# A change to a kernel

A Trainium2 kernel in Tile. Each change is traced through the code before it is run; then its result is given, and at the end why.

## The inputs

From the reference program:

~~~python
kernel_name = 'mk_gnn_preln_d2_gnn_r16_0e59d2'
~~~

The reference program's inputs, by name, type and shape:

~~~text
x: float32 [3125, 256]
src: int32 [103125]
dst: int32 [103125]
edge_type_8: int32 [103125]
L0_gnn_W0: float32 [8, 256, 256]
L0_gnn_b0: float32 [256]
L0_gnn_W1: float32 [8, 256, 256]
L0_gnn_b1: float32 [256]
L1_gnn_W_nb: float32 [256, 256]
L1_gnn_b_nb: float32 [256]
L1_gnn_W_self: float32 [256, 256]
L1_gnn_b_self: float32 [256]
~~~

## The kernel

This version passes the check below. Parts that the changes do not touch are left out, as marked.

~~~python
import math
from contextlib import ExitStack
import concourse.bass as bass
import concourse.tile as tile
from concourse import mybir
from concourse._compat import with_exitstack
F32 = mybir.dt.float32
FR = mybir.dt.float32r
BF = mybir.dt.bfloat16
I32 = mybir.dt.int32
I16 = mybir.dt.int16
AF = mybir.ActivationFunctionType
OP = mybir.AluOpType
AX = mybir.AxisListType
PSUM = bass.MemoryType.PSUM
DRAM = bass.MemoryType.DRAM
N = 3125
D = 256
R = 8
E = 103125
NT = 25
NP = NT * 128
NJ = 806
EP = NJ * 128
GN = 8
NG = (N + 1 + GN - 1) // GN
GC = 3
CAP = GC * 128
GW = NT * GN
EPS = 1e-5
ABOVE = 40.0
BELOW = 75.0
# ... lines 33 to 38 stand in the diff
    return 5.0 * math.sqrt(1e5 * max(q * (1.0 - q), 0.0)) / 33.0 + 4.0
def _chunk_range(j):
    e0, e1 = 128 * j, 128 * j + 127
    lo = e0 / 33.0 - _slack(e0 / E)
    hi = e1 / 33.0 + _slack(min(e1 / E, 1.0))
    return max(int(math.floor(lo)), 0), min(int(math.ceil(hi)), N)
def _windows():
    ws = []
    j = 0
    while j < NJ:
        lo = _chunk_range(j)[0]
        lo = min(lo, NP - 128)
        k = j
        cap = 128 if j < NJ - 64 else 12 if j < NJ - 36 else 6
        while k < min(NJ, j + cap) and _chunk_range(k)[1] <= lo + 127:
            k += 1
        hi = _chunk_range(k - 1)[1]
        ws.append((lo, hi, j, k))
        j = k
    return ws
WINDOWS = _windows()
def _start_range(g):
    c = 33.0 * GN * g
    q = min(c / E, 1.0)
    s = 5.0 * math.sqrt(1e5 * q * (1.0 - q)) + 64.0
    return max(int((c - s) // 128), 0), min(int((c + s) // 128) + 1, NJ)
@with_exitstack
def gnn_kernel(ctx: ExitStack, tc, x, src_c, dst_c, et_c, src_r, dst_r, base, W0, b0, W1, b1,
               WnT, bn, WsT, bs, out):
    nc = tc.nc
    cst = ctx.enter_context(tc.tile_pool(name="cst", bufs=1))
    dr = ctx.enter_context(tc.tile_pool(name="dr", bufs=1, space=DRAM))
    tab0 = dr.tile([N, R * D], F32, name="tab0")
    tab1 = dr.tile([N, R * D], F32, name="tab1")
    pairs = dr.tile([EP, 2], F32, name="pairs")
    adj = dr.tile([NT, 128, NT * 128], F32, name="adj")
# ... lines 75 to 82 stand in the diff
                   allow_small_or_imprecise_dtypes=True)
    dif = cst.tile([128, 384], F32, name="dif")
    nc.gpsimd.iota(dif, pattern=[[1, 384]], base=-128, channel_multiplier=-1,
                   allow_small_or_imprecise_dtypes=True)
    shf = cst.tile([128, 384], F32, name="shf")
    nc.vector.tensor_scalar(shf, dif, 0.0, None, op0=OP.is_equal)
    ident = shf[:, 128:256]
    eps = cst.tile([128, 1], F32, name="eps")
    nc.gpsimd.memset(eps, EPS)
    shift = cst.tile([128, 1], F32, name="shift")
    nc.gpsimd.memset(shift, SHIFT)
    ones = cst.tile([128, 128], F32, name="ones")
    nc.gpsimd.memset(ones, 1.0)
    idx = cst.tile([128, NJ], I32, name="idx")
    dcf = cst.tile([128, NJ], F32, name="dcf")
    dwf = cst.tile([128, NJ], F32, name="dwf")
    bad = cst.tile([1, 1], F32, name="bad")
    fi = cst.tile([1, 1], I32, name="fi")
    fi2 = cst.tile([1, 1], I32, name="fi2")
    nc.vector.memset(fi2, 0)
    def bcast(ap, n):
        return bass.AP(tensor=ap.tensor, offset=ap.offset, ap=[[0, 128], [1, n]])
    bt0 = cst.tile([128, 2, D], F32, name="bt0")
    bt1 = cst.tile([128, 2, D], F32, name="bt1")
    bsn = cst.tile([128, 2, D], F32, name="bsn")
    def split(pool, src, shape, tag):
        hi = pool.tile(shape, FR, name=tag + "h", tag=tag + "h")
        lo = pool.tile(shape, FR, name=tag + "l", tag=tag + "l")
# ... lines 111 to 129 stand in the diff
        mv = pool.tile([128, 2], F32, name="mv")
        nc.vector.bn_aggr(mv, st)
        rs = pool.tile([128, 1], F32, name="rs")
        nc.scalar.activation(rs, mv[:, 1:2], AF.Sqrt, bias=eps)
        nc.vector.reciprocal(rs, rs)
        nm = pool.tile([128, 1], F32, name="nm")
        nc.vector.tensor_scalar(nm, mv[:, 0:1], rs, -1.0, op0=OP.mult, op1=OP.mult)
        nc.scalar.activation(h, xt, AF.Relu, bias=nm, scale=rs)
    def weights(pool, W, eng, later=None):
        hi = pool.tile([128, 2, R * D], FR, name="Wh", tag="Wh")
        lo = pool.tile([128, 2, R * D], FR, name="Wl", tag="Wl")
        for q in range(4):
            raw = pool.tile([128, 2, 512], F32, name="raw", tag="raw", bufs=4)
            for k in range(2):
                eng.dma_start(raw[:, k, :].rearrange("p (r o) -> p r o", r=2),
                              W[2 * q:2 * q + 2, 128 * k:128 * k + 128, :].rearrange("r i o -> i r o"))
            def part(raw=raw, c=slice(512 * q, 512 * q + 512)):
                for k in range(2):
                    nc.scalar.copy(hi[:, k, c], raw[:, k, :])
                    nc.vector.tensor_tensor(lo[:, k, c], raw[:, k, :], hi[:, k, c], op=OP.subtract)
            if later is None:
                part()
            else:
                later.append(part)
        return hi, lo
    def weights_sn(pool):
        hi = pool.tile([128, 2, 2 * D], FR, name="Sh", tag="Sh")
        lo = pool.tile([128, 2, 2 * D], FR, name="Sl", tag="Sl")
# ... lines 158 to 160 left out
        rw = raw.rearrange("p k a o -> p k (a o)")
        nc.scalar.copy(hi, rw)
        nc.vector.tensor_tensor(lo, rw, hi, op=OP.subtract)
        return hi, lo
    def relation_rows(wk, rw, p_tp, p_T, h, W, bt, tab, t):
        hT = transposed(wk, p_tp, h)
        row = rw.tile([128, R * D], F32, name="row", tag="row")
        for q in range(R // 2):
            ps = p_T.tile([128, 512], F32, name="psT", tag="psT")
            products(ps, hT, W, 512 * q, 512 * q + 512)
            pre = rw.tile([128, 512], F32, name="pre", tag="pre")
            nc.vector.tensor_tensor(pre, ps, bt.rearrange("p k o -> p (k o)"), op=OP.add)
            nc.scalar.activation(row[:, 512 * q:512 * q + 512], pre, AF.Relu)
            if t == NT - 1:
                p = N - 128 * t
                nc.sync.dma_start(tab[128 * t:N, 512 * q:512 * q + 512], row[:p, 512 * q:512 * q + 512])
        if t < NT - 1:
            nc.sync.dma_start(tab[128 * t:128 * t + 128, :], row)
    def finish(wk, sm, p_tp, p_T, Wsn, t, agg):
        rows = slice(128 * t, 128 * t + 128)
        xt = wk.tile([128, D], F32, name="xt", tag="xt")
        nc.sync.dma_start(xt, x[rows, :])
        x1 = wk.tile([128, D], F32, name="x1", tag="x1")
        nc.vector.tensor_tensor(x1, agg, xt, op=OP.add)
        nc.sync.dma_start(x1d[rows, :], x1)
        h = wk.tile([128, D], F32, name="h", tag="h")
        layernorm_relu(sm, x1, h)
        nc.sync.dma_start(hd[rows, :], h)
        hT = transposed(wk, p_tp, h)
        ps = p_T.tile([128, 512], F32, name="psT", tag="psT")
        products(ps, hT, Wsn, 0, 512)
        sn = wk.tile([128, 2, D], F32, name="sn", tag="sn")
        nc.vector.tensor_tensor(sn, ps.rearrange("p (k o) -> p k o", k=2), bsn, op=OP.add)
        nc.sync.dma_start(sd[rows, :], sn[:, 0, :])
        nc.sync.dma_start(nbd[rows, :], sn[:, 1, :])
        return x1, h, sn[:, 0, :], sn[:, 1, :]
    starts = cst.tile([1, NG], I32, name="starts")
    with ExitStack() as es:
        w0 = es.enter_context(tc.tile_pool(name="w0", bufs=1))
        wk = es.enter_context(tc.tile_pool(name="wk0", bufs=3))
        sm = es.enter_context(tc.tile_pool(name="sm0", bufs=6))
        pp = es.enter_context(tc.tile_pool(name="prep", bufs=1))
        p_tp = es.enter_context(tc.tile_pool(name="p_tp0", bufs=2, space=PSUM))
        p_T = es.enter_context(tc.tile_pool(name="p_T0", bufs=4, space=PSUM))
        p_f = es.enter_context(tc.tile_pool(name="p_f", bufs=1, space=PSUM))
        def load_x(t):
            xt = wk.tile([128, D], F32, name="xt", tag="xt")
            nc.sync.dma_start(xt, x[128 * t:128 * t + 128, :])
            return xt
        def normalized(t):
            h = wk.tile([128, D], F32, name="h", tag="h")
            layernorm_relu(sm, load_x(t), h)
            return h
        ahead = [normalized(0)]
        W0s = weights(w0, W0, nc.sync)
# ... lines 216 to 218 left out
        for nm in ("d", "s", "e", "dr", "sr"):
            ints[nm] = pp.tile([128, NJ], I32, name="i" + nm)
        stb = pp.tile([1, NG], F32, name="stb")
        def load_edges():
            for nm, srcd in (("d", dst_c), ("s", src_c), ("e", et_c), ("dr", dst_r), ("sr", src_r)):
                nc.gpsimd.dma_start(ints[nm], srcd)
            nc.gpsimd.dma_start(stb, base)
            for bt, lb in ((bt1, (b1, b1)), (bsn, (bs, bn))):
                for k in range(2):
                    nc.gpsimd.dma_start(bt[:, k, :], bcast(lb[k], D))
        def window_offsets():
            nc.vector.tensor_copy(dcf, ints["d"])
            for lo, hi, j0, j1 in WINDOWS:
                nc.vector.tensor_scalar(dwf[:, j0:j1], dcf[:, j0:j1], float(lo), None, op0=OP.subtract)
        def gather_rows():
            nc.vector.scalar_tensor_tensor(idx, ints["s"], 8.0, ints["e"], op0=OP.mult, op1=OP.add)
        def window_test():
            mm = pp.tile([128, 2], F32, name="mm")
            nc.vector.tensor_reduce(mm[:, 0:1], dwf, AX.X, OP.max)
            nc.vector.tensor_reduce(mm[:, 1:2], dwf, AX.X, OP.min)
            nc.vector.tensor_scalar(mm[:, 1:2], mm[:, 1:2], -1.0, 127.0, op0=OP.mult, op1=OP.add)
            mx = pp.tile([128, 1], F32, name="mx")
            nc.vector.tensor_reduce(mx, mm, AX.X, OP.max)
            pm = p_f.tile([1, 128], F32, name="pm", tag="pf")
            nc.tensor.transpose(pm, mx, ident)
            fl = pp.tile([1, 1], F32, name="fl")
            nc.vector.tensor_reduce(fl, pm, AX.X, OP.max)
            nc.vector.tensor_scalar(fi, fl, 127.0, None, op0=OP.is_le)
        def edge_pairs():
            a2, c2 = ints["sr"], ints["dr"]
            pr = pp.tile([128, NJ, 2], F32, name="pr")
            t1 = pp.tile([128, NJ], F32, name="t1")
            t2 = pp.tile([128, NJ], F32, name="t2")
            def quotient(q, v, n):
                nc.vector.tensor_scalar(q, v, 1.0 / n, (n - 1) / (2.0 * n), op0=OP.mult, op1=OP.subtract)
                nc.vector.tensor_scalar(q, q, ROUND, ROUND, op0=OP.add, op1=OP.subtract)
            quotient(t1, a2, 128)
            nc.vector.scalar_tensor_tensor(pr[:, :, 1], t1, -128.0, a2, op0=OP.mult, op1=OP.add)
            quotient(t2, c2, GN)
            nc.vector.scalar_tensor_tensor(t2, t2, float(GW - GN), c2, op0=OP.mult, op1=OP.add)
            nc.vector.scalar_tensor_tensor(pr[:, :, 0], t1, float(GN), t2, op0=OP.mult, op1=OP.add)
            nc.sync.dma_start(pairs.rearrange("(p j) k -> p (j k)", p=128), pr.rearrange("p j k -> p (j k)"))
        cnt = pp.tile([128, NG], F32, name="cnt")
        scr = pp.tile([128, NJ], F32, name="scr")
        def group_counts(g0, g1):
            for g in range(g0, min(g1, NG)):
                j0, j1 = _start_range(g)
                nc.vector.tensor_scalar(scr[:, j0:j1], dcf[:, j0:j1], float(GN * g), None, op0=OP.is_lt,
                                        op1=OP.add, accum_out=cnt[:, g:g + 1])
        def group_starts():
            pc = p_f.tile([1, NG], F32, name="pc", tag="pf")
            nc.tensor.matmul(pc, ones[:, 0:1], cnt, start=True, stop=True)
            nc.vector.tensor_tensor(stb, stb, pc, op=OP.add)
            nc.vector.tensor_scalar(starts, stb, float(EP - CAP), 0.0, op0=OP.min, op1=OP.max)
        steps = {0: load_edges, 3: window_offsets, 4: window_test, 5: gather_rows, 6: edge_pairs, 20: group_starts}
        per_tile = -(-NG // 10)
        for i in range(10):
            steps[8 + i] = lambda i=i: group_counts(i * per_tile, (i + 1) * per_tile)
        for t in range(NT):
            h = ahead.pop(0) if ahead else normalized(t)
            relation_rows(wk, wk, p_tp, p_T, h, W0s, bt0, tab0, t)
            if t in steps:
# ... lines 281 to 295 stand in the diff
            p_w = lay.enter_context(tc.tile_pool(name="p_w", bufs=2, space=PSUM))
            p_c = lay.enter_context(tc.tile_pool(name="p_c", bufs=1, space=PSUM))
# ... lines 298 to 348 stand in the diff
                        g = state["f"]
                        state["f"] = g + 1
                        pg = ag.tile([128, GC, 2], F32, name="pg", tag="pg", bufs=8)
                        st = nc.sync.value_load(starts[0:1, g:g + 1], min_val=0, max_val=EP - CAP)
# ... lines 353 to 400 stand in the diff
            smax = big.tile([128, D], F32, name="smax")
# ... lines 402 to 457 stand in the diff
                    tabs[b] = [tbl.tile([128, max(BLOCKS), 512], FR, name=n, tag=n) for n in ("th", "tl")]
                th, tl = tabs[b]
                ex = ek.tile([128, 512], F32, name="ex", tag="ex")
# ... lines 461 to 478 stand in the diff
            r1 = ek.tile([128, 2], F32, name="r1", tag="r1")
            nc.vector.tensor_reduce(r1[:, 0:1], v, AX.XY, OP.max)
            nc.vector.tensor_reduce(r1[:, 1:2], acnt, AX.X, OP.add)
            pr1 = p_tp.tile([1, 2, 128], F32, name="pr1", tag="tp")
            nc.tensor.transpose(pr1[:, 0, :], r1[:, 0:1], ident)
            nc.tensor.transpose(pr1[:, 1, :], r1[:, 1:2], ident)
            f = ek.tile([1, 2], F32, name="f", tag="f")
            nc.vector.tensor_reduce(f[:, 0:1], pr1[:, 0, :], AX.X, OP.max)
            nc.vector.tensor_reduce(f[:, 1:2], pr1[:, 1, :], AX.X, OP.add)
# ... lines 488 to 513 stand in the diff
            ga = es.enter_context(tc.tile_pool(name="ga", bufs=1))
            sm = es.enter_context(tc.tile_pool(name="smg", bufs=4))
            p_g = es.enter_context(tc.tile_pool(name="p_g", bufs=2, space=PSUM))
            p_tp = es.enter_context(tc.tile_pool(name="p_tpg", bufs=1, space=PSUM))
            p_T = es.enter_context(tc.tile_pool(name="p_Tg", bufs=2, space=PSUM))
            W1s = weights(ga, W1, nc.scalar)
            Wsn = weights_sn(ga)
            def aggregate_any(tab):
                tv = tab.rearrange("n (r o) -> (n r) o", o=D)
                acc = ga.tile([128, NT, D], F32, name="accg", tag="accg")
                nc.vector.memset(acc, 0.0)
                with tc.For_i(0, NJ, 1) as j:
                    ix = gl.tile([128, 1], I32, name="ix", tag="ix")
                    nc.vector.tensor_copy(ix, idx[:, bass.ds(j, 1)])
                    dd = gl.tile([128, 1], F32, name="dd", tag="dd")
                    nc.vector.tensor_copy(dd, dcf[:, bass.ds(j, 1)])
# ... lines 530 to 533 left out
                    for t in range(NT):
                        dt_ = gl.tile([128, 1], F32, name="dt_", tag="dt_")
                        nc.vector.tensor_scalar(dt_, dd, float(128 * t), None, op0=OP.subtract)
                        oh = gl.tile([128, 128], F32, name="ohg", tag="ohg")
                        nc.vector.tensor_scalar(oh, iota, dt_, None, op0=OP.is_equal)
                        ps = p_g.tile([128, D], F32, name="psg", tag="psg")
                        nc.tensor.matmul(ps, oh, g, start=True, stop=True)
                        nc.vector.tensor_tensor(acc[:, t, :], acc[:, t, :], ps, op=OP.add)
                return acc
            acc = aggregate_any(tab0)
            for t in range(NT):
                relation_rows(gl, gl, p_tp, p_T, acc[:, t, :], W1s, bt1, tab1, t)
            acc = aggregate_any(tab1)
            for t in range(NT):
                finish(gl, sm, p_tp, p_T, Wsn, t, acc[:, t, :])
    fv2 = nc.values_load(fi2[0:1, 0:1], min_val=0, max_val=1)
    with tc.If(fv2 < 1):
        with ExitStack() as es:
            g1 = es.enter_context(tc.tile_pool(name="g1", bufs=1))
            g2 = es.enter_context(tc.tile_pool(name="g2", bufs=2))
            p_g = es.enter_context(tc.tile_pool(name="p_g1", bufs=4, space=PSUM))
            iots = g1.tile([128, NP], F32, name="iots")
            nc.gpsimd.iota(iots, pattern=[[1, NP]], base=0, channel_multiplier=0,
                           allow_small_or_imprecise_dtypes=True)
            scf = g1.tile([128, NJ], F32, name="scf")
            dgf = g1.tile([128, NJ], F32, name="dgf")
            for dst_f, src_d in ((scf, src_c), (dgf, dst_c)):
                raw = g1.tile([128, NJ], I32, name="rawi", tag="rawi")
                nc.sync.dma_start(raw, src_d)
                nc.vector.tensor_copy(dst_f, raw)
            A = g1.tile([128, NP], F32, name="A")
            nb = g1.tile([128, D], F32, name="nbg")
            mx = g1.tile([128, D], F32, name="mxg")
            den = g1.tile([128, D], F32, name="deng")
            num = g1.tile([128, D], F32, name="numg")
            RB = 25
            def rows(src_d, r, tag):
# ... lines 571 to 578 left out
            for t in range(NT):
                nc.vector.memset(A, 0.0)
                with tc.For_i(0, NJ, 1) as j:
# ... lines 582 to 584 left out
                    nc.vector.tensor_scalar(dc, dgf[:, bass.ds(j, 1)], float(128 * t), None, op0=OP.subtract)
                    od = g2.tile([128, 128], BF, name="od", tag="od")
                    nc.vector.tensor_scalar(od, iota, dc, None, op0=OP.is_equal)
                    os_ = g1.tile([128, NP], BF, name="os_", tag="os_")
                    nc.vector.tensor_scalar(os_, iots, sc, None, op0=OP.is_equal)
                    for c0 in range(0, NP, 512):
                        c1 = min(c0 + 512, NP)
                        ps = p_g.tile([128, 512], F32, name="psn", tag="psn")
# ... lines 593 to 625 left out
                x1 = g1.tile([128, D], F32, name="x1g", tag="x1g")
                nc.sync.dma_start(x1, x1d[128 * t:128 * t + 128, :])
                hh = g1.tile([128, D], F32, name="hhg", tag="hhg")
# ... lines 629 to 637 left out
def layout(x, src, dst, edge_type_8, L0_gnn_W0, L0_gnn_b0, L0_gnn_W1, L0_gnn_b1,
# ... lines 639 to 649 left out
    row = lambda v: v.reshape(128, NJ)
# ... lines 651 to 657 left out
def kernel(**inputs):
# ... lines 659 to 663 left out
    args = [nc.dram_tensor(f"in_{k}_dram", arrays[f"in_{k}_dram"].shape,
                           mybir.dt.from_np(arrays[f"in_{k}_dram"].dtype), kind="ExternalInput").ap()
            for k in _ORDER]
    args.append(nc.dram_tensor("out_0_dram", (NP, D), F32, kind="ExternalOutput").ap())
# ... lines 668 to 671 left out
~~~

## The check

Each version is built for the chip and then run in the instruction-level simulator with its race detector on. The run must end, and the outputs must be finite and agree with the reference within bounds. A version can fail by a data race, a semaphore race, a deadlock, NaN or inf, wrong values, a read of memory that it has not written, or a refusal by the build. The simulator fills memory that was never written with NaN and refuses most reads of bytes that still belong to an earlier tile. Tile gives a tile its slot at its first write; tiles of one tag take their slots in the order in which the code first writes them, while other ready work may be reordered; a deadlock over slots is found when the kernel is built.

## Change 1, to the kernel above

~~~diff
--- before.py
+++ after.py
@@ -33,6 +33,11 @@
 SHIFT = 10.0
 TINY = 1e-36
 ROUND = 12582912.0
+GB = 14
+OB = 10
+AHEAD = 5
+SLOT = 0.58
+TG = 3
 BLOCKS = [3, 3, 3, 3, 3, 3, 2, 2, 1, 2]
 BIG = 3.0e38
 def _slack(q):
@@ -75,8 +80,7 @@
     x1d = dr.tile([NP, D], F32, name="x1d")
     hd = dr.tile([NP, D], F32, name="hd")
     sd = dr.tile([NP, D], F32, name="sd")
-    xzd = dr.tile([NP, D], F32, name="xzd")
-    wd = dr.tile([NP, D], F32, name="wd")
+    xwd = dr.tile([NP, 2 * D], F32, name="xwd")
     nbd = dr.tile([NP, D], F32, name="nbd")
     iota = cst.tile([128, 128], F32, name="iota")
     nc.gpsimd.iota(iota, pattern=[[1, 128]], base=0, channel_multiplier=0,
@@ -111,19 +115,23 @@
         nc.scalar.copy(hi, src)
         nc.vector.tensor_tensor(lo, src, hi, op=OP.subtract)
         return hi, lo
-    def transposed(pool, psp, h):
+    def transposes(psp, h):
         pt = psp.tile([128, 2, 128], F32, name="pt", tag="tp")
         for k in range(2):
             nc.tensor.transpose(pt[:, k, :], h[:, 128 * k:128 * k + 128], ident)
-        return split(pool, pt, [128, 2, 128], "hT")
-    def products(ps, hT, W, c0, c1):
+        return pt
+    def transposed(pool, psp, h):
+        return split(pool, transposes(psp, h), [128, 2, 128], "hT")
+    def products_in(ps, hT, W, c0, c1):
         th, tl = hT
         wh, wl = W
-        ops = []
         for k in range(2):
-            ops += [(th, wh, k), (th, wl, k), (tl, wh, k)]
-        for i, (a, b, k) in enumerate(ops):
-            nc.tensor.matmul(ps, a[:, k, :], b[:, k, c0:c1], start=i == 0, stop=i == len(ops) - 1)
+            for i, (a, b) in enumerate(((th, wh), (th, wl), (tl, wh))):
+                nc.tensor.matmul(ps, a[:, k, :], b[:, k, c0:c1], start=k == 0 and i == 0, stop=k == 1 and i == 2)
+            yield 0.65
+    def products(ps, hT, W, c0, c1):
+        for _ in products_in(ps, hT, W, c0, c1):
+            pass
     def layernorm_relu(pool, xt, h):
         st = pool.tile([128, 6], F32, name="st")
         nc.vector.bn_stats(st, xt)
@@ -281,15 +289,18 @@
                 steps[t]()
     fv = nc.values_load(fi[0:1, 0:1], min_val=0, max_val=1)
     with tc.If(fv > 0) as cond:
-        fast = ExitStack()
-        with fast as fs:
+        with ExitStack() as fs:
+            fs.enter_context(tc.manual_schedule())
             per = fs.enter_context(tc.tile_pool(name="per", bufs=1))
             iotw = per.tile([128, GW], I16, name="iotw")
             nc.gpsimd.iota(iotw, pattern=[[1, GW]], base=0, channel_multiplier=0)
             acnt = per.tile([128, NG], F32, name="acnt")
             nodeg = per.tile([128, NT], F32, name="nodeg")
+            gbuf = [per.tile([128, D + 1], F32, name=f"g{i}") for i in range(GB)]
+            for g in gbuf:
+                nc.vector.memset(g[:, D:D + 1], 1.0)
             lay = fs.enter_context(ExitStack())
-            op_ = lay.enter_context(tc.tile_pool(name="oh", bufs=12))
+            op_ = lay.enter_context(tc.tile_pool(name="oh", bufs=OB))
             wv = lay.enter_context(tc.tile_pool(name="wv", bufs=10))
             wk = lay.enter_context(tc.tile_pool(name="wk", bufs=2))
             sm = lay.enter_context(tc.tile_pool(name="sm", bufs=4))
@@ -298,51 +309,78 @@
             p_tp = lay.enter_context(tc.tile_pool(name="p_tp", bufs=1, space=PSUM))
             p_T = lay.enter_context(tc.tile_pool(name="p_T", bufs=2, space=PSUM))
             p_a = lay.enter_context(tc.tile_pool(name="p_a", bufs=2, space=PSUM))
-            NB = 14
-            gbuf = []
-            for i in range(NB):
-                g = per.tile([128, D + 1], F32, name=f"g{i}")
-                nc.vector.memset(g[:, D:D + 1], 1.0)
-                gbuf.append(g)
-            def aggregate(tab, wid, done, tick):
+            urgent = []
+            later = []
+            clock = {"credit": 0.0}
+            def advance(queue):
+                for g in list(queue):
+                    try:
+                        clock["credit"] -= next(g)
+                    except StopIteration:
+                        queue.remove(g)
+            def tick():
+                clock["credit"] = min(clock["credit"] + SLOT, 2 * SLOT)
+                advance(urgent)
+                while later and clock["credit"] > 0:
+                    head = later[:1]
+                    advance(head)
+                    if not head:
+                        later.pop(0)
+            def drain(queue):
+                while queue:
+                    advance(queue)
+            def tile_sum(nxt, vals, wid):
+                use = [u for u in vals if WINDOWS[u][0] <= min(128 * nxt + 127, N) and WINDOWS[u][1] >= 128 * nxt]
+                pc = p_c.tile([128, D + 1], F32, name="pcm", tag="pcm")
+                for i, u in enumerate(use):
+                    d = WINDOWS[u][0] - 128 * nxt
+                    nc.tensor.matmul(pc[:, :wid], shf[:, 128 - d:256 - d], vals[u][:, :wid],
+                                     start=i == 0, stop=i == len(use) - 1)
+                return pc, 0.43 * len(use)
+            def aggregate(tab, wid, done, each):
                 tv = tab.rearrange("n (r o) -> (n r) o", o=D)
                 vals = {}
-                nxt = 0
+                last = [max(u for u, (l, h, _, _) in enumerate(WINDOWS) if l <= min(128 * t + 127, N) and h >= 128 * t)
+                        for t in range(NT)]
+                pws = {}
+                hot = {}
+                def one_hot(j):
+                    if j < NJ:
+                        hot[j] = op_.tile([128, 128], F32, name="oh", tag="oh")
+                        nc.vector.tensor_scalar(hot[j], iota, dwf[:, j:j + 1], None, op0=OP.is_equal)
+                def window(w, pw):
+                    yield 0
+                    vals[w] = wv.tile([128, D + 1], F32, name="wt", tag="wt")
+                    nc.scalar.copy(vals[w][:, :wid], pw[:, :wid])
+                    yield 0
+                    for t in range(NT):
+                        if last[t] == w:
+                            pc, c = tile_sum(t, vals, wid)
+                            yield c
+                            urgent.append(done(t, pc))
+                for j in range(AHEAD):
+                    one_hot(j)
                 for w, (lo, hi, j0, j1) in enumerate(WINDOWS):
                     pw = p_w.tile([128, D + 1], F32, name="pw", tag="pw")
                     for j in range(j0, j1):
-                        g = gbuf[j % NB]
+                        g = gbuf[j % GB]
                         nc.gpsimd.indirect_dma_start(
                             out=g[:, 0:D], out_offset=None, in_=tv,
                             in_offset=bass.IndirectOffsetOnAxis(ap=idx[:, j:j + 1], axis=0))
-                        oh = op_.tile([128, 128], F32, name="oh", tag="oh")
-                        nc.vector.tensor_scalar(oh, iota, dwf[:, j:j + 1], None, op0=OP.is_equal)
-                        nc.tensor.matmul(pw[:, :wid], oh, g[:, :wid], start=j == j0, stop=j == j1 - 1)
-                        tick(j)
-                    wt = wv.tile([128, D + 1], F32, name="wt", tag="wt")
-                    nc.scalar.copy(wt[:, :wid], pw[:, :wid])
-                    vals[w] = wt
-                    while nxt < NT:
-                        use = [u for u, (l, h, _, _) in enumerate(WINDOWS)
-                               if l <= min(128 * nxt + 127, N) and h >= 128 * nxt]
-                        if use[-1] > w:
-                            break
-                        pc = p_c.tile([128, D + 1], F32, name="pcm", tag="pcm")
-                        for i, u in enumerate(use):
-                            d = WINDOWS[u][0] - 128 * nxt
-                            nc.tensor.matmul(pc[:, :wid], shf[:, 128 - d:256 - d], vals[u][:, :wid],
-                                             start=i == 0, stop=i == len(use) - 1)
-                        done(nxt, pc)
-                        nxt += 1
+                        one_hot(j + AHEAD)
+                        nc.tensor.matmul(pw[:, :wid], hot.pop(j), g[:, :wid], start=j == j0, stop=j == j1 - 1)
+                        each(j)
+                        tick()
+                    urgent.append(window(w, pw))
+                drain(urgent)
             with ExitStack() as es:
                 w1 = es.enter_context(tc.tile_pool(name="w1", bufs=1))
                 rw = es.enter_context(tc.tile_pool(name="rw", bufs=2))
                 ab = es.enter_context(tc.tile_pool(name="ab", bufs=2))
-                ag = es.enter_context(tc.tile_pool(name="ag", bufs=4))
-                es.enter_context(tc.manual_schedule(engines={mybir.EngineType.SP}))
-                later = []
-                W1s = weights(w1, W1, nc.scalar, later)
-                state = {"g": 0, "f": 0, "at": None}
+                ag = es.enter_context(tc.tile_pool(name="ag", bufs=2 * GC))
+                parts = []
+                W1h, W1l = weights(w1, W1, nc.sync, parts)
+                state = {"f": 0, "at": {}}
                 fetched = {}
                 def fetch_pairs(n):
                     while state["f"] < min(n, NG):
@@ -353,48 +391,75 @@
                         nc.sync.dma_start(pg.rearrange("p c k -> p (c k)"),
                                           pairs[bass.ds(st, CAP), :].rearrange("(p c) k -> p (c k)", c=GC))
                         fetched[g] = pg
-                def adjacency_group():
-                    g = state["g"]
-                    state["g"] = g + 1
+                def adjacency_group(g):
                     t, q = divmod(g, 128 // GN)
                     if q == 0:
-                        state["at"] = ab.tile([128, NT, 128], FR, name="at", tag="at")
+                        at = ab.tile([128, NT, 128], FR, name="at", tag="at")
+                        state["at"][t] = at
                         if t == NT - 1:
-                            nc.vector.memset(state["at"].bitcast(F32), 0.0)
-                    at = state["at"]
-                    fetch_pairs(g + 6)
+                            c = GN * (NG - g)
+                            for u in range(NT):
+                                nc.gpsimd.memset(at[:, u, c:].bitcast(F32), 0.0)
+                    at = state["at"][t]
+                    fetch_pairs(g + 5)
                     pg = fetched.pop(g)
                     v = ag.tile([128, GC], F32, name="v", tag="v")
                     nc.vector.tensor_scalar(v, pg[:, :, 0], float(GW * g), None, op0=OP.subtract)
-                    ps = p_a.tile([128, GW], F32, name="psA", tag="psA")
+                    os_ = []
                     for c in range(GC):
                         ol = ag.tile([128, 128], BF, name="ol", tag="ol")
                         nc.vector.tensor_scalar(ol, iotw[:, 0:128], pg[:, c, 1:2], None, op0=OP.is_equal)
                         ov = ag.tile([128, GW], BF, name="ov", tag="ov")
                         nc.vector.tensor_scalar(ov, iotw, v[:, c:c + 1], None, op0=OP.is_equal)
+                        os_.append((ol, ov))
+                    yield 0
+                    ps = p_a.tile([128, GW], F32, name="psA", tag="psA")
+                    for c, (ol, ov) in enumerate(os_):
                         nc.tensor.matmul(ps, ol, ov, start=c == 0, stop=c == GC - 1)
+                    yield 0.27
                     nc.scalar.activation(at[:, :, GN * q:GN * q + GN], ps.rearrange("p (a b) -> p a b", b=GN),
                                          AF.Copy, accum_out=acnt[:, g:g + 1])
                     if q == 128 // GN - 1 or g == NG - 1:
                         for h in range(5):
+                            yield 0
                             nc.sync.dma_start(adj[t, :, 640 * h:640 * h + 640],
                                               at[:, 5 * h:5 * h + 5, :].rearrange("p a b -> p (a b)").bitcast(F32))
-                def tick_a(j):
-                    if later and j >= 12 and j % 6 == 0:
-                        later.pop(0)()
-                    while state["g"] < NG and state["g"] < NG * (j - 8) / (NJ - 60):
-                        adjacency_group()
+                def each_a(j):
+                    if parts and j >= 6 and j % 5 == 0:
+                        parts.pop(0)()
+                    while state["n"] < NG and state["n"] < NG * (j - 6) / (NJ - 40):
+                        urgent.append(adjacency_group(state["n"]))
+                        state["n"] += 1
+                state["n"] = 0
                 def after_a(t, pc):
                     h1 = wk.tile([128, D], F32, name="h", tag="h")
                     nc.scalar.copy(h1, pc[:, 0:D])
                     nc.vector.tensor_scalar(nodeg[:, t:t + 1], pc[:, D:D + 1], 0.0, None, op0=OP.is_equal)
-                    relation_rows(wk, rw, p_tp, p_T, h1, W1s, bt1, tab1, t)
-                aggregate(tab0, D + 1, after_a, tick_a)
-            fin = fs.enter_context(ExitStack())
-            big = fin.enter_context(tc.tile_pool(name="big", bufs=1))
-            tbl = fin.enter_context(tc.tile_pool(name="tbl", bufs=2))
-            ek = fin.enter_context(tc.tile_pool(name="ek", bufs=2))
-            aq = fin.enter_context(tc.tile_pool(name="aq", bufs=4))
+                    yield 0
+                    pt = transposes(p_tp, h1)
+                    yield 0.22
+                    hh, hl = split(wk, pt, [128, 2, 128], "hT")
+                    yield 0
+                    row = rw.tile([128, R * D], F32, name="row", tag="row")
+                    for q in range(R // 2):
+                        ps = p_T.tile([128, 512], F32, name="psT", tag="psT")
+                        yield from products_in(ps, (hh, hl), (W1h, W1l), 512 * q, 512 * q + 512)
+                        pre = rw.tile([128, 512], F32, name="pre", tag="pre")
+                        nc.vector.tensor_tensor(pre, ps, bt1.rearrange("p k o -> p (k o)"), op=OP.add)
+                        yield 0
+                        c = slice(512 * q, 512 * q + 512)
+                        nc.scalar.activation(row[:, c], pre, AF.Relu)
+                        if t == NT - 1:
+                            p = N - 128 * t
+                            nc.sync.dma_start(tab1[128 * t:N, c], row[:p, c])
+                    if t < NT - 1:
+                        yield 0
+                        nc.sync.dma_start(tab1[128 * t:128 * t + 128, :], row)
+                aggregate(tab0, D + 1, after_a, each_a)
+            big = fs.enter_context(tc.tile_pool(name="big", bufs=1))
+            tbl = fs.enter_context(tc.tile_pool(name="tbl", bufs=2))
+            ek = fs.enter_context(tc.tile_pool(name="ek", bufs=2))
+            aq = fs.enter_context(tc.tile_pool(name="aq", bufs=4))
             Wsn = weights_sn(big)
             acc = big.tile([128, NT, 512], F32, name="acc")
             M0 = big.tile([128, D], F32, name="M0")
@@ -402,56 +467,88 @@
             smin = big.tile([128, D], F32, name="smin")
             first = [sum(BLOCKS[:i]) for i in range(len(BLOCKS))]
             block_of = [i for i, n in enumerate(BLOCKS) for _ in range(n)]
+            final = len(BLOCKS) - 1
             tabs = {}
-            jobs = []
-            def reference_max(s):
-                pt = p_tp.tile([128, 2, 128], F32, name="pt", tag="tp")
-                for k in range(2):
-                    nc.tensor.transpose(pt[:, k, :], s[:, 128 * k:128 * k + 128], ident)
-                mcol = ek.tile([128, 2], F32, name="mcol", tag="mcol")
-                nc.vector.tensor_reduce(mcol, pt, AX.X, OP.max)
-                dg = ek.tile([128, D], F32, name="dg", tag="dg")
-                for k in range(2):
-                    nc.vector.tensor_scalar(dg[:, 128 * k:128 * k + 128], ident, mcol[:, k:k + 1], None, op0=OP.mult)
-                pM = p_c.tile([128, D], F32, name="pM", tag="pcm")
-                nc.tensor.matmul(pM, ones, dg, start=True, stop=True)
-                nc.scalar.copy(M0, pM)
-            def partial(b, t, po, fresh=True):
+            def partial(b, av, po, fresh):
                 th, tl = tabs[b]
                 n = BLOCKS[b]
-                a = aq.tile([128, max(BLOCKS), 128], FR, name="a", tag="a")
-                av = a[:, :n, :].rearrange("p a b -> p (a b)")
-                nc.sync.dma_start(av.bitcast(F32), adj[t, :, 128 * first[b]:128 * (first[b] + n)])
                 for u in range(n):
-                    nc.tensor.matmul(po, a[:, u, :], th[:, u, :], start=fresh and u == 0, stop=False)
-                    nc.tensor.matmul(po, a[:, u, :], tl[:, u, :], start=False, stop=u == n - 1)
-            def run_job():
-                b, t = jobs.pop(0)
-                po = p_a.tile([128, 512], F32, name="po", tag="psA")
-                partial(b, t, po)
-                if b == 0:
-                    nc.scalar.copy(acc[:, t, :], po)
-                else:
-                    nc.vector.tensor_tensor(acc[:, t, :], acc[:, t, :], po, op=OP.add)
+                    nc.tensor.matmul(po, av[:, u, :], th[:, u, :], start=fresh and u == 0, stop=False)
+                    nc.tensor.matmul(po, av[:, u, :], tl[:, u, :], start=False, stop=u == n - 1)
+                    yield 0.43
+            def jobs(b):
+                n = BLOCKS[b]
+                loaded = {}
+                def load(t):
+                    if t < NT:
+                        a = aq.tile([128, max(BLOCKS), 128], FR, name="a", tag="a")
+                        loaded[t] = a
+                        nc.sync.dma_start(a[:, :n, :].rearrange("p a b -> p (a b)").bitcast(F32),
+                                          adj[t, :, 128 * first[b]:128 * (first[b] + n)])
+                load(0)
+                load(1)
+                prev = None
+                for t in range(NT):
+                    load(t + 2)
+                    po = p_a.tile([128, 512], F32, name="po", tag="psA")
+                    yield from partial(b, loaded.pop(t), po, True)
+                    if b == 0:
+                        nc.scalar.copy(acc[:, t, :], po)
+                    else:
+                        nc.vector.tensor_tensor(acc[:, t, :], acc[:, t, :], po, op=OP.add)
             def after_b(t, pc):
-                x1, h, s, nb = finish(wk, sm, p_tp, p_T, Wsn, t, pc[:, 0:D])
-                xz = wk.tile([128, D], F32, name="xz", tag="xz")
-                nc.vector.scalar_tensor_tensor(xz, h, nodeg[:, t:t + 1], x1, op0=OP.mult, op1=OP.add)
-                nc.sync.dma_start(xzd[128 * t:128 * t + 128, :], xz)
+                rows = slice(128 * t, 128 * t + 128)
                 p = min(128, N - 128 * t)
+                xt = wk.tile([128, D], F32, name="xt", tag="xt")
+                nc.sync.dma_start(xt, x[rows, :])
+                yield 0
+                yield 0
+                x1 = wk.tile([128, D], F32, name="x1", tag="x1")
+                nc.vector.tensor_tensor(x1, pc[:, 0:D], xt, op=OP.add)
+                st = sm.tile([128, 6], F32, name="st")
+                nc.vector.bn_stats(st, x1)
+                mv = sm.tile([128, 2], F32, name="mv")
+                nc.vector.bn_aggr(mv, st)
+                yield 0
+                nc.sync.dma_start(x1d[rows, :], x1)
+                rs = sm.tile([128, 1], F32, name="rs")
+                nc.scalar.activation(rs, mv[:, 1:2], AF.Sqrt, bias=eps)
+                yield 0
+                nc.vector.reciprocal(rs, rs)
+                nm = sm.tile([128, 1], F32, name="nm")
+                nc.vector.tensor_scalar(nm, mv[:, 0:1], rs, -1.0, op0=OP.mult, op1=OP.mult)
+                yield 0
+                h = wk.tile([128, D], F32, name="h", tag="h")
+                nc.scalar.activation(h, x1, AF.Relu, bias=nm, scale=rs)
+                yield 0
+                nc.sync.dma_start(hd[rows, :], h)
+                pt = transposes(p_tp, h)
+                xw = wk.tile([128, 2, D], F32, name="xw", tag="xw")
+                nc.vector.scalar_tensor_tensor(xw[:, 0, :], h, nodeg[:, t:t + 1], x1, op0=OP.mult, op1=OP.add)
+                yield 0.22
+                hT = split(wk, pt, [128, 2, 128], "hT")
+                yield 0
+                ps = p_T.tile([128, 512], F32, name="psT", tag="psT")
+                yield from products_in(ps, hT, Wsn, 0, 512)
+                sn = wk.tile([128, 2, D], F32, name="sn", tag="sn")
+                nc.vector.tensor_tensor(sn, ps.rearrange("p (k o) -> p k o", k=2), bsn, op=OP.add)
+                s, nb = sn[:, 0, :], sn[:, 1, :]
+                yield 0
+                nc.sync.dma_start(sd[rows, :], s)
+                nc.sync.dma_start(nbd[rows, :], nb)
                 if t == 0:
-                    nc.vector.tensor_copy(smax, s)
-                    nc.vector.tensor_copy(smin, s)
-                    reference_max(s)
-                else:
-                    nc.vector.tensor_tensor(smax[:p], smax[:p], s[:p], op=OP.max)
-                    nc.vector.tensor_tensor(smin[:p], smin[:p], s[:p], op=OP.min)
-                wf = wk.tile([128, 2, D], F32, name="wf", tag="wf")
-                nc.vector.tensor_tensor(wf[:, 0, :], nb, M0, op=OP.add)
-                nc.vector.tensor_tensor(wf[:, 1, :], nb, M0, op=OP.add)
-                nc.vector.tensor_tensor(wf[:, 0, :], wf[:, 0, :], wf[:, 1, :], op=OP.subtract)
-                nc.scalar.activation(wf[:, 1, :], wf[:, 0, :], AF.Exp)
-                nc.sync.dma_start(wd[128 * t:128 * t + 128, :], wf[:, 1, :])
+                    pt = transposes(p_tp, s)
+                    mcol = ek.tile([128, 2], F32, name="mcol", tag="mcol")
+                    nc.vector.tensor_reduce(mcol, pt, AX.X, OP.max)
+                    dg = ek.tile([128, D], F32, name="dg", tag="ex")
+                    for k in range(2):
+                        nc.vector.tensor_scalar(dg[:, 128 * k:128 * k + 128], ident, mcol[:, k:k + 1], None, op0=OP.mult)
+                    yield 0
+                    pM = p_c.tile([128, D], F32, name="pM", tag="pcm")
+                    nc.tensor.matmul(pM, ones, dg, start=True, stop=True)
+                    yield 0.43
+                    nc.scalar.copy(M0, pM)
+                    yield 0
                 b = block_of[t]
                 i = t - first[b]
                 if i == 0:
@@ -461,18 +558,33 @@
                 nc.vector.tensor_tensor(ex[:, 0:D], s, M0, op=OP.subtract)
                 if p < 128:
                     nc.vector.tensor_scalar(ex[:, 0:D], ex[:, 0:D], ABOVE, None, op0=OP.min)
+                yield 0
                 nc.scalar.activation(ex[:, 0:D], ex[:, 0:D], AF.Exp, bias=shift)
+                wf = wk.tile([128, 2, D], F32, name="wf", tag="wf")
+                nc.vector.tensor_tensor(wf[:, 0, :], nb, M0, op=OP.add)
+                nc.vector.tensor_tensor(wf[:, 1, :], nb, M0, op=OP.add)
+                nc.vector.tensor_tensor(wf[:, 0, :], wf[:, 0, :], wf[:, 1, :], op=OP.subtract)
+                yield 0
+                nc.scalar.activation(xw[:, 1, :], wf[:, 0, :], AF.Exp)
                 nc.vector.tensor_tensor(ex[:, D:], ex[:, 0:D], h, op=OP.mult)
+                yield 0
+                nc.sync.dma_start(xwd[rows, :], xw.rearrange("p k o -> p (k o)"))
                 nc.scalar.copy(th[:, i, :], ex)
+                yield 0
                 nc.vector.tensor_tensor(tl[:, i, :], ex, th[:, i, :], op=OP.subtract)
-                if i == BLOCKS[b] - 1 and b < len(BLOCKS) - 1:
-                    jobs.extend((b, u) for u in range(NT))
-            def tick_b(j):
-                if jobs and (j % 3 == 0 or j > 760):
-                    run_job()
-            aggregate(tab1, D, after_b, tick_b)
-            while jobs:
-                run_job()
+                if t == 0:
+                    nc.vector.tensor_copy(smax, s)
+                    nc.vector.tensor_copy(smin, s)
+                else:
+                    nc.vector.tensor_tensor(smax[:p], smax[:p], s[:p], op=OP.max)
+                    nc.vector.tensor_tensor(smin[:p], smin[:p], s[:p], op=OP.min)
+                yield 0
+                if i == BLOCKS[b] - 1 and b < final:
+                    later.append(jobs(b))
+            aggregate(tab1, D, after_b, lambda j: None)
+            while later:
+                for _ in later.pop(0):
+                    pass
             v = ek.tile([128, 2, D], F32, name="v2", tag="ex")
             nc.vector.scalar_tensor_tensor(v[:, 0, :], smax, ABOVE, M0, op0=OP.subtract, op1=OP.subtract)
             nc.vector.scalar_tensor_tensor(v[:, 1, :], M0, BELOW, smin, op0=OP.subtract, op1=OP.subtract)
@@ -488,26 +600,38 @@
             nc.vector.tensor_scalar(f[:, 0:1], f[:, 0:1], 0.0, None, op0=OP.is_le)
             nc.vector.tensor_scalar(f[:, 1:2], f[:, 1:2], float(EP), None, op0=OP.is_equal)
             nc.vector.tensor_tensor(fi2, f[:, 0:1], f[:, 1:2], op=OP.mult)
-            b = len(BLOCKS) - 1
             tails = [(p_a, "psA"), (p_T, "psT"), (p_a, "psA"), (p_T, "psT"), (p_w, "pw"), (p_w, "pw")]
+            nf = BLOCKS[final]
+            pend = []
+            def finish_tile(t, num, den, xz):
+                nc.gpsimd.tensor_tensor(num, num, den, op=OP.mult)
+                nc.gpsimd.tensor_tensor(num, num, xz, op=OP.add)
+                nc.sync.dma_start(out[128 * t:128 * t + 128, :], num)
             for t in range(NT):
-                xz = ek.tile([128, D], F32, name="xzo", tag="xzo", bufs=3)
-                nc.sync.dma_start(xz, xzd[128 * t:128 * t + 128, :])
-                w = ek.tile([128, D], F32, name="w", tag="w", bufs=3)
-                nc.scalar.dma_start(w, wd[128 * t:128 * t + 128, :])
+                if t % TG == 0:
+                    n = min(TG, NT - t)
+                    a = aq.tile([128, TG, nf, 128], FR, name="af", tag="af", bufs=2)
+                    nc.sync.dma_start(a[:, :n].rearrange("p t a b -> p t (a b)").bitcast(F32),
+                                      adj[t:t + n, :, 128 * first[final]:128 * NT].rearrange("t p c -> p t c"))
+                    xws = aq.tile([128, TG, 2, D], F32, name="xws", tag="xws", bufs=2)
+                    nc.sync.dma_start(xws[:, :n].rearrange("p t k o -> p t (k o)"),
+                                      xwd[128 * t:128 * (t + n), :].rearrange("(t p) c -> p t c", p=128))
+                xz, w = xws[:, t % TG, 0, :], xws[:, t % TG, 1, :]
                 pool, tag = tails[t % len(tails)]
                 po = pool.tile([128, 512], F32, name="po", tag=tag)
                 nc.tensor.matmul(po, ident, acc[:, t, :], start=True, stop=False)
-                partial(b, t, po, False)
-                num = ek.tile([128, D], F32, name="num", tag="num", bufs=3)
+                for _ in partial(final, a[:, t % TG], po, False):
+                    pass
+                num = ek.tile([128, D], F32, name="num", tag="num", bufs=4)
                 nc.scalar.copy(num, po[:, D:])
-                den = ek.tile([128, D], F32, name="den", tag="den", bufs=3)
+                den = ek.tile([128, D], F32, name="den", tag="den", bufs=4)
                 nc.vector.scalar_tensor_tensor(den, po[:, 0:D], TINY, w, op0=OP.max, op1=OP.mult)
                 nc.vector.reciprocal(den, den)
                 nc.gpsimd.tensor_tensor(num, num, w, op=OP.mult)
-                nc.gpsimd.tensor_tensor(num, num, den, op=OP.mult)
-                nc.gpsimd.tensor_tensor(num, num, xz, op=OP.add)
-                nc.sync.dma_start(out[128 * t:128 * t + 128, :], num)
+                if pend:
+                    finish_tile(*pend.pop())
+                pend.append((t, num, den, xz))
+            finish_tile(*pend.pop())
     with cond.Else():
         with ExitStack() as es:
             gl = es.enter_context(tc.tile_pool(name="gl", bufs=2))
~~~

### Trace

1. Hunks in order.
 - Constants `GB`, `OB`, `AHEAD`, `SLOT = 0.58`, `TG`.
 - DRAM: `xzd` and `wd` become one `xwd` of [3200, 512].
 - `transposed`/`products` split; `products_in` is a generator.
 - `tc.manual_schedule()` now has no engine list; formerly it named SP, in the first pass only. `gbuf` moves up; tag `oh` goes from 12 to 10 slots.
 - `urgent`/`later` generator queues, `tick`, `drain`; `aggregate` rewritten (tags `pw`, `pcm`, `wt`, `oh`).
 - Adjacency groups become generators (tags `at`, `pg`, `v`, `ol`, `ov`, `psA`); `after_a` is a generator.
 - `jobs(b)` a generator over `tabs[b]` (tags `th`, `tl`, `tbl` bufs=2); `after_b` a generator.
 - Tail: batched `af`/`xws` loads, delayed `finish_tile` on GpSimd.

2. PSUM: `p_w` 2, `p_c` 1, `p_tp` 1, `p_T` 2, `p_a` 2 gives 8 banks, what the Trainium skill's PSUM page allows. A `pcm` tile is 257 fp32, under the 512 of a bank. `finish_tile` on GpSimd touches `num`, `den`, `xz`, all SBUF; legal.

3. One-hots: five are made ahead, then `one_hot(j + AHEAD)` before the matmul pops `hot[j]`; six live at most, ten slots. From j=801 on `j < NJ` stops the making. `gbuf` column D is set to one before any matmul reads it. Closed.

4. `at` of tile 24: NG=391, g=384, c=8*7=56; columns 56..127 get the memset and groups 384..390 write 0..55. Every byte is written. `ol`/`ov` take three slots a group out of six, and their matmuls follow one tick later; groups start at about 391/766 per tick. Closed.

5. `xwd`: row block t gets both halves of `xw` in one DMA, read later as [p, t, c]. Last batch t=24, n=1: rows 3072..3199. `adj[t:t+n, :, 128*23:3200]` has 256 columns, equal to nf=2 blocks. In bounds.

6. Question: do all `th`/`tl` slots come free before the next first write? Tag `th` has two slots, so block b+2's first write needs the last read of block b by `jobs(b)`. Those reads are issued from `later`, at a pace set by `SLOT`; under the manual schedule that code order is the engines' order. Block 7 is tiles 20, 21; block 8 is tile 22; block 9 is tiles 23, 24. The pace at the end must be counted.

7. Windows near the end, from `_slack` and the caps, followed from j=0. Starts come out 0, 29, 54, 77, ... 663, 684, 705, 727, 750; then cap 12 gives 762, 774; cap 6 gives 780, 786, 792, 798, 804. Their `lo`: 684→2631, 705→2714, 727→2801, 750→2892, 762→2940, 774→2988, 780→about 3013, 786→about 3037, 792→3061, 798 and 804→3072 by the clamp.
 - `last[21]` needs lo<=2815: window 727, ending at j=749.
 - `last[22]` needs lo<=2943: window 762, ending at 773.
 - `last[23]` needs lo<=3071: window 792, ending at 797.
 - `last[24]`: window 804, ending at 805.

8. A window generator appended after tick e is idle at e+1, copies at e+2, sums at e+3, appends `done` at e+4; `done` first runs at e+5. `after_b` for t>0 has 16 yields (two, stats, sqrt, reciprocal, relu, transposes, split, two products, `sn`, subtract, exp, second exp, `th` copy, `tl`), so call 15 holds `nc.scalar.copy(th[:, i, :], ex)` and call 17 runs `later.append(jobs(b))`.
 - Tile 21 starts at 754, so `jobs(7)` is appended at tick 770.
 - Tile 23 starts at 802; ticks 802..805 give calls 1..4, the rest fall in `drain(urgent)`.

9. Work in `jobs(7)`: 25 tiles * 2 blocks * 0.43 = 21.5. Credit: at most 1.16 on hand at 770, then 35 ticks * 0.58 = 20.3. Urgent work in that span takes: tile 22's sum, four windows, 1.72; its transposes and products, 1.52; tile 23's sum, six windows (750 to 792), 2.58. That leaves about 15.6. So some 36 or 37 of 50 steps are issued by tick 805, near t=18 of 25. Does `drain` issue the rest? It calls `advance(queue)` on `urgent` alone; `while later:` comes only after `aggregate` returns. The remaining reads of block 7's tables therefore lie, in code order, behind the whole drain.

10. Earlier blocks, as a control: `jobs(6)` is appended near tick 704 and has 66 ticks, about 38 less some 6, for 21.5; it finishes before tile 22's `th` write at tick 792. Full blocks have about 99 ticks for 32.25. Those close; only the last reuse is short.

11. Does the shortfall close a cycle, or only stall ScalarE? Drain round d=1 is tile 23's call 5, so its `th` copy is in round 11. Window 804 idles in round 1, copies in 2, sums in 3, appends in 4; tile 24's call 1 is round 5, call 8 (`hT = split(...)`, a `nc.scalar.copy`) is round 12, and its products are in rounds 13 and 14.
 - ScalarE: tile 23's `th` copy of block 9 waits for block 7's slot; tile 24's `hT` copy stands behind it. The skill's PSUM page states that the ScalarE queue is strict FIFO.
 - TensorE: tile 24's `products_in` waits for that `hT`; the rest of `jobs(7)`, whose matmuls release the slot, stands behind those products. The skill's TensorE page gives matmuls in program order.
 The circle is `th` copy → end of `jobs(7)` → tile 24's products → `hT` copy → `th` copy. No line between them frees a slot.

12. Sensitivity: the deficit is about 6 of 21.5, so a window boundary off by one chunk (0.58) does not lift it. Data values play no part; windows and credits are constants of the build.

13. Remaining places: `wt` has ten slots and tile 24 needs only the newest windows; `pcm` is read at `after_b` call 3, before the next sum. The full SBUF sum cannot be formed from the printed lines.

14. Weighed: the slot cycle on `th` in the drain of the second pass is certain on the code order that `tc.manual_schedule()` imposes, and is met when the kernel is built. No race, NaN or bad value precedes it. The residual doubt is how strictly that schedule holds every engine to code order. The forecast is a deadlock over slots.

Verdict before the run: it deadlocks (chance of passing: 9 in 100).

### Result

The version deadlocked.

~~~text
DeadlockException: Deadlock detected!
Tile th_28816 (needed by I-28836, InstTensorCopy from kernel.py::572) is waiting for a slot of tag 'th' (without tag= or offset=, a tile's tag is its name) of pool 'tbl' (bufs=2); all of that tag's slots are held by th_27821, th_28576.
If the tiles on a line above must be live at the same time, raise bufs= for their tag or give some of them another tag.
  line 792, in kernel: with tile.TileContext(nc) as tc:
~~~

## Trying a fix

Steps 9 and 11 hold. `th_28816` is block 9's table, and its first write is `I-28836` at line 572. `th_27821` and `th_28576` are blocks 7 and 8 in the two `tbl` slots. The rest of `jobs(7)` must precede that write in code order.

~~~diff
--- before.py
+++ after.py
@@ -470,4 +470,5 @@
             final = len(BLOCKS) - 1
             tabs = {}
+            spent = set()
             def partial(b, av, po, fresh):
                 th, tl = tabs[b]
@@ -497,4 +498,5 @@
                     else:
                         nc.vector.tensor_tensor(acc[:, t, :], acc[:, t, :], po, op=OP.add)
+                spent.add(b)
             def after_b(t, pc):
                 rows = slice(128 * t, 128 * t + 128)
@@ -553,4 +555,7 @@
                 i = t - first[b]
                 if i == 0:
+                    while later and b > 1 and b - 2 not in spent:
+                        for _ in later.pop(0):
+                            pass
                     tabs[b] = [tbl.tile([128, max(BLOCKS), 512], FR, name=n, tag=n) for n in ("th", "tl")]
                 th, tl = tabs[b]
~~~

Before block b takes its tables, every read of block b-2 is now issued, so both `th` and `tl` have a free slot whatever the pace. The forced steps use only `a` (three of four slots live) and `psA`, which each tile releases in order; `later` is never mid-advance while `urgent` runs. For block 9, `jobs(8)` stays queued. The remaining risk is a second fault in the tail, or in SBUF space, that the deadlock hid. Chance of passing: 84 in 100.

The patched version passed the check.

The run confirms that issuing the rest of `jobs(b - 2)` before block b's tables clears the deadlock; the patched version was not run on a chip. The patch cures the fault and keeps the change. It gives up, where a job runs late, the spreading of its steps between other work, and those steps are not charged to `credit`. The same guard covers `tl`. The sentence that the rest of `jobs(7)` must precede that write in code order asks for more than the rule does: it is enough that no read of block 7's tables stands behind work that waits for that write, and the patch's placement is one way to ensure this. That the tables named are those of blocks 7, 8 and 9 is inferred from the trace's count.

## Why change 1 failed

A slot is handed on only after the last read of its previous tile, so under an imposed order that read must not stand on its engine behind work that waits, directly or through other engines, for the new tile's first write. The rule comes from the message and the code, with ScalarE's FIFO and in-order matmuls as in step 11. Before the change, the second pass had no manual schedule, and `tick_b` ran a whole job at every third gather, then at each one after 760.

On a chip. The build stops while the instructions are being ordered, so no program exists and nothing reaches a chip.

The trace in hindsight. The forecast was right. Steps 9 and 11 decided it. Step 8's count holds: for t>0 the printed `after_b` has 16 yields, so the `th` copy is in call 15 and the append in call 17. Step 7's window starts rest on a hand count not shown in full. The result settles step 14's doubt: the schedule holds engines tightly enough for the cycle. The patched version passes with that schedule and with `SLOT` unchanged.

To carry over. When table reads move into a credit-paced generator under a manual schedule, check that no read of the slot's previous tile stands behind work that waits for the new tile's first write, especially where the drain leaves that queue out. Placing every such read before that write in code order is a safe way to get this, though a later read is not by itself a deadlock.
